# A change to a kernel

A Trainium2 kernel in Tile for eight cores. Each change is traced through the code before it is run; then its result is given, and at the end why.

## The reference

~~~python
import numpy as np
import jax
import jax.numpy as jnp
def _softmax(x, axis=-1):
    return jax.nn.softmax(x, axis=axis)
def _gelu(x):
    return jax.nn.gelu(x, approximate=True)
def _silu(x):
    return jax.nn.silu(x)
def _sigmoid(x):
    return jax.nn.sigmoid(x)
def _layernorm(x, axis=-1, eps=1e-05):
    m = jnp.mean(x, axis=axis, keepdims=True)
    v = jnp.var(x, axis=axis, keepdims=True)
    return (x - m) / jnp.sqrt(v + eps)
def _scatter_add(tgt, idx, src, axis=0):
    return tgt.at[idx].add(src)
def _segment_sum(src, seg, n):
    return jax.ops.segment_sum(src, seg, n)
kernel_name = 'mk_flamingo_gated_d1_seqx_r4_38a899'
def setup_float32(seed: int=0):
    np.random.seed(seed)
    _w = jnp.asarray
    def _rec_inputs():
        import jax
        import jax.numpy as jnp
        _rk = jax.random.key(0)
        x = -0.0003929 + 0.9999 * jax.random.normal(jax.random.fold_in(_rk, 1), (8, 256, 256), jnp.float32)
        _lenS = 256 - jax.random.randint(jax.random.fold_in(_rk, 7), (8,), 0, max(1, 256 // 4) + 1, jnp.int32)
        _lenS2 = 256 - jax.random.randint(jax.random.fold_in(_rk, 8), (8,), 0, max(1, 256 // 4) + 1, jnp.int32)
        _ctx_512P = jax.random.normal(jax.random.fold_in(_rk, 11), (8, 16, 128), jnp.float32)
        _ctx_512c = jax.random.dirichlet(jax.random.fold_in(_rk, 511), 0.3 * jnp.ones((16,), jnp.float32), (8, 256))
        _ctx_512t = jnp.einsum('bsk,bkd->bsd', _ctx_512c, _ctx_512P)
        _ctx_512t = _ctx_512t * jax.lax.rsqrt(jnp.mean(jnp.square(_ctx_512t)) + 1e-12) * 0.953939
        ctx_512 = -1.39393e-06 + 0.999914 * (_ctx_512t + 0.3 * jax.random.normal(jax.random.fold_in(_rk, 611), (8, 256, 128), jnp.float32))
        _g = jax.random.normal(jax.random.fold_in(_rk, 9001), (2, 1), jnp.float32)
        _g = jnp.sign(_g) * jnp.maximum(jnp.abs(_g), 1.0) + (_g == 0) * 1.0
        g_xattn = _g[0]
        g_ffn = _g[1]
        return (x, ctx_512, g_xattn, g_ffn)
    x, ctx_512, g_xattn, g_ffn = _rec_inputs()
    def _L0_xattn_setup():
        import jax, jax.numpy as jnp
        import numpy as np
        HEADS = 16
        D_MODEL = 256
        IMG_MODEL = 128
        D_K = D_MODEL // HEADS
        key = jax.random.key(0)
        ks = jax.random.split(key, 12)
        B, LQ, LKV = (8, 512, 256)
        s_dm = 1.0 / np.sqrt(D_MODEL)
        s_im = 1.0 / np.sqrt(IMG_MODEL)
        return {'q': jax.random.normal(ks[0], (B, LQ, D_MODEL), jnp.float32), 'k': jax.random.normal(ks[1], (B, LKV, IMG_MODEL), jnp.float32), 'v': jax.random.normal(ks[2], (B, LKV, IMG_MODEL), jnp.float32), 'Wq': jax.random.normal(ks[3], (D_MODEL, D_MODEL), jnp.float32) * s_dm, 'bq': jnp.zeros((D_MODEL,), jnp.float32), 'Wk': jax.random.normal(ks[4], (IMG_MODEL, D_MODEL), jnp.float32) * s_im, 'bk': jnp.zeros((D_MODEL,), jnp.float32), 'Wv': jax.random.normal(ks[5], (IMG_MODEL, D_MODEL), jnp.float32) * s_im, 'bv': jnp.zeros((D_MODEL,), jnp.float32), 'Wo': jax.random.normal(ks[6], (D_MODEL, D_MODEL), jnp.float32) * s_dm, 'bo': jnp.zeros((D_MODEL,), jnp.float32)}
    _L0_xattn_all = _L0_xattn_setup()
    _L0_xattn_in = {k: v for k, v in _L0_xattn_all.items() if k in ('Wq', 'bq', 'Wk', 'bk', 'Wv', 'bv', 'Wo', 'bo')}
    del _L0_xattn_all
    def _L0_ffn_setup():
        import jax, jax.numpy as jnp
        import numpy as np
        D_MODEL = 256
        D_FF = 704
        N_EXPERTS = 8
        key = jax.random.key(0)
        k_in, k1, k2, k3 = jax.random.split(key, 4)
        scale = 0.02
        inputs = jax.random.normal(k_in, (4, N_EXPERTS * 512, D_MODEL), dtype=jnp.float32)
        w1 = jax.random.normal(k1, (N_EXPERTS, D_MODEL, D_FF), dtype=jnp.float32) * scale
        w3 = jax.random.normal(k3, (N_EXPERTS, D_MODEL, D_FF), dtype=jnp.float32) * scale
        w2 = jax.random.normal(k2, (N_EXPERTS, D_FF, D_MODEL), dtype=jnp.float32) * scale
        return {'inputs': inputs, 'w1': w1, 'w3': w3, 'w2': w2}
    _L0_ffn_all = _L0_ffn_setup()
    _L0_ffn_in = {k: v for k, v in _L0_ffn_all.items() if k in ('w1', 'w3', 'w2')}
    del _L0_ffn_all
    return {'x': x, 'ctx_512': ctx_512, 'g_xattn': g_xattn, 'g_ffn': g_ffn, 'L0_xattn_Wq': _L0_xattn_in['Wq'], 'L0_xattn_bq': _L0_xattn_in['bq'], 'L0_xattn_Wk': _L0_xattn_in['Wk'], 'L0_xattn_bk': _L0_xattn_in['bk'], 'L0_xattn_Wv': _L0_xattn_in['Wv'], 'L0_xattn_bv': _L0_xattn_in['bv'], 'L0_xattn_Wo': _L0_xattn_in['Wo'], 'L0_xattn_bo': _L0_xattn_in['bo'], 'L0_ffn_w1': _L0_ffn_in['w1'], 'L0_ffn_w3': _L0_ffn_in['w3'], 'L0_ffn_w2': _L0_ffn_in['w2']}
def reference_float32(x, ctx_512, g_xattn, g_ffn, L0_xattn_Wq, L0_xattn_bq, L0_xattn_Wk, L0_xattn_bk, L0_xattn_Wv, L0_xattn_bv, L0_xattn_Wo, L0_xattn_bo, L0_ffn_w1, L0_ffn_w3, L0_ffn_w2):
    import jax
    import jax.numpy as jnp
    def _L0_xattn_ref(q, k, v, Wq, bq, Wk, bk, Wv, bv, Wo, bo):
        import jax, jax.numpy as jnp
        import numpy as np
        HEADS = 16
        D_MODEL = 256
        IMG_MODEL = 128
        D_K = D_MODEL // HEADS
        B, LQ, _ = q.shape
        LKV = k.shape[1]
        qh = (q @ Wq + bq).reshape(B, LQ, HEADS, D_K).transpose(0, 2, 1, 3)
        kh = (k @ Wk + bk).reshape(B, LKV, HEADS, D_K).transpose(0, 2, 1, 3)
        vh = (v @ Wv + bv).reshape(B, LKV, HEADS, D_K).transpose(0, 2, 1, 3)
        scale = 1.0 / np.sqrt(D_K)
        scores = jnp.einsum('bhqd,bhkd->bhqk', qh, kh) * scale
        attn = jax.nn.softmax(scores, axis=-1)
        out = jnp.einsum('bhqk,bhkd->bhqd', attn, vh)
        concat = out.transpose(0, 2, 1, 3).reshape(B, LQ, D_MODEL)
        return concat @ Wo + bo
    def _L0_ffn_ref(inputs, w1, w3, w2):
        import jax, jax.numpy as jnp
        import numpy as np
        D_MODEL = 256
        D_FF = 704
        N_EXPERTS = 8
        B, T, D = inputs.shape
        E = w1.shape[0]
        C = T // E
        x = inputs.reshape(B, E, C, D)
        gate = jnp.einsum('becd,edf->becf', x, w1)
        up = jnp.einsum('becd,edf->becf', x, w3)
        h = jax.nn.silu(gate) * up
        out = jnp.einsum('becf,efd->becd', h, w2)
        return out.reshape(B, T, D)
    x = x + jnp.tanh(g_xattn[0]) * _L0_xattn_ref(_layernorm(x, axis=-1), ctx_512, ctx_512, L0_xattn_Wq, L0_xattn_bq, L0_xattn_Wk, L0_xattn_bk, L0_xattn_Wv, L0_xattn_bv, L0_xattn_Wo, L0_xattn_bo)
    x = x + jnp.tanh(g_ffn[0]) * _L0_ffn_ref(_layernorm(x, axis=-1), L0_ffn_w1, L0_ffn_w3, L0_ffn_w2)
    return x
_drawn_inputs = setup_float32
def setup_float32(seed=0):
    import zlib
    import numpy as np
    out = dict(_drawn_inputs(seed))
    spreads = {'L0_xattn_bq': (0.0, 0.486),
     'L0_xattn_bk': (0.0, 0.8),
     'L0_xattn_bv': (0.0, 0.1),
     'L0_xattn_bo': (0.0, 0.1)}
    factors = {}
    for name, (base, spread) in spreads.items():
        noise = np.random.default_rng([zlib.crc32(name.encode()), seed]).standard_normal(out[name].shape)
        drawn = base * np.exp(spread * noise) if base else spread * noise
        out[name] = jnp.asarray(drawn.astype(out[name].dtype))
    for name, factor in factors.items():
        out[name] = (out[name] * factor).astype(out[name].dtype)
    return out
def setup_inputs():
    return {k: jnp.asarray(v).astype(jnp.bfloat16) for k, v in setup_float32(0).items()}
def reference(**inputs):
    out = reference_float32(**{k: v.astype(jnp.float32) for k, v in inputs.items()})
    return jax.tree.map(lambda v: v.astype(jnp.bfloat16), out)
~~~

## The kernel

This version passes the check below.

~~~python
from concourse import mybir
BF = mybir.dt.bfloat16
F32 = mybir.dt.float32
ALU = mybir.AluOpType
ACT = mybir.ActivationFunctionType
GROUPS = [list(range(8))]
EIGHT = ("core_a", "core_b", "hbm")
def input_shard_spec():
    return {
        "x": (EIGHT, None, None),
        "ctx_512": (EIGHT, None, None),
        "L0_ffn_w1": (EIGHT, None, None),
        "L0_ffn_w3": (EIGHT, None, None),
        "L0_ffn_w2": (EIGHT, None, None),
    }
def kernel(tc, ins, outs):
    nc = tc.nc
    with (
        tc.sbuf_pool(name="const", bufs=1) as cp,
        tc.sbuf_pool(name="work", bufs=2) as wp,
        tc.sbuf_pool(name="pt", bufs=4) as ptp,
        tc.psum_pool(name="ps_s", bufs=2) as pss,
        tc.psum_pool(name="ps_m", bufs=4) as psm,
    ):
        x2r = cp.tile([128, 2, 256], BF, name="x2r")
        xcr = cp.tile([128, 2, 256], BF, name="xcr")
        every = cp.tile([64, 16, 2, 256], BF, name="every")
        with tc.manual_schedule():
            body(tc, nc, ins, outs[0], cp, wp, ptp, pss, psm, x2r, xcr, every)
def body(tc, nc, ins, out, cp, wp, ptp, pss, psm, x2r, xcr, every):
    ones = cp.tile([128, 256], BF, name="ones")
    nc.vector.memset(ones[:], 1.0)
    brow = cp.tile([128, 2, 16, 32], BF, name="brow")
    nc.vector.memset(brow[:], 0.0)
    bv_row = cp.tile([128, 256], BF, name="bv_row")
    nc.vector.memset(bv_row[:], 0.0)
    wk_pad = cp.tile([128, 16, 32], BF, name="wk_pad")
    nc.vector.memset(wk_pad[:, :, 16:32], 0.0)
    wo = cp.tile([128, 3, 256], BF, name="wo")
    nc.vector.memset(wo[:, 2, :], 0.0)
    zeros = cp.tile([128, 272], BF, name="zeros")
    nc.vector.memset(zeros[:], 0.0)
    v_aug = cp.tile([128, 2, 16, 17], BF, name="v_aug")
    nc.vector.memset(v_aug[:, :, :, 16:17], 1.0)
    x_sb = cp.tile([128, 2, 256], BF, name="x_sb")
    nc.sync.dma_start(out=x_sb[:], in_=ins["x"][0, :, :].rearrange("(p t) d -> p t d", t=2))
    ctx_sb = cp.tile([128, 2, 128], BF, name="ctx_sb")
    nc.gpsimd.dma_start(out=ctx_sb[:], in_=ins["ctx_512"][0, :, :].rearrange("(p k) c -> p k c", k=2))
    wq_sb = cp.tile([128, 2, 256], BF, name="wq_sb")
    nc.sync.dma_start(out=wq_sb[:], in_=ins["L0_xattn_Wq"][:, :].rearrange("(k p) c -> p k c", p=128))
    wk_sb = cp.tile([128, 256], BF, name="wk_sb")
    nc.scalar.dma_start(out=wk_sb[:], in_=ins["L0_xattn_Wk"][:, :])
    nc.scalar.preload_act_table(ACT.Exp)
    for i, b in ((1, "L0_xattn_bk"), (0, "L0_xattn_bq")):
        nc.sync.dma_start(out=brow[0:1, i, :, 0:16], in_=ins[b][:].unsqueeze(0).rearrange("o (h i) -> o h i", i=16))
    wv_sb = cp.tile([128, 256], BF, name="wv_sb")
    nc.sync.dma_start(out=wv_sb[:], in_=ins["L0_xattn_Wv"][:, :])
    nc.sync.dma_start(out=wo[:, 0:2, :], in_=ins["L0_xattn_Wo"][:, :].rearrange("(k p) o -> p k o", p=128))
    w1_sb = cp.tile([128, 2, 704], BF, name="w1_sb")
    w3_sb = cp.tile([128, 2, 704], BF, name="w3_sb")
    w2_sb = cp.tile([128, 6, 256], BF, name="w2_sb")
    nc.sync.dma_start(out=w1_sb[:], in_=ins["L0_ffn_w1"][0, :, :].rearrange("(k p) f -> p k f", p=128))
    nc.sync.dma_start(out=w3_sb[:], in_=ins["L0_ffn_w3"][0, :, :].rearrange("(k p) f -> p k f", p=128))
    nc.sync.dma_start(out=w2_sb[:, 0:5, :], in_=ins["L0_ffn_w2"][0, 0:640, :].rearrange("(k p) f -> p k f", p=128))
    nc.sync.dma_start(out=w2_sb[0:64, 5, :], in_=ins["L0_ffn_w2"][0, 640:704, :])
    ident = cp.tile([128, 128], BF, name="ident")
    nc.gpsimd.affine_select(
        out=ident[:], in_=ones[:, 0:128], compare_op=ALU.is_equal, fill=0.0, base=0,
        pattern=[[-1, 128]], channel_multiplier=1,
    )
    wq_pad = cp.tile([128, 2, 16, 32], BF, name="wq_pad")
    nc.gpsimd.memset(wq_pad[:, :, :, 16:32], 0.0)
    mhalf = cp.tile([128, 1], F32, name="mhalf")
    nc.gpsimd.memset(mhalf[:], -0.5)
    g_sb = cp.tile([128, 2], BF, name="g_sb")
    nc.gpsimd.dma_start(out=bv_row[0:1, :], in_=ins["L0_xattn_bv"][:].unsqueeze(0))
    nc.gpsimd.dma_start(out=g_sb[:, 0:1], in_=ins["g_xattn"][:].unsqueeze(0).partition_broadcast(128))
    nc.gpsimd.dma_start(out=wo[0:1, 2, :], in_=ins["L0_xattn_bo"][:].unsqueeze(0))
    tg = cp.tile([128, 2], F32, name="tg")
    warm = psm.tile([128, 256], F32, name="warm", tag="m")
    def warm_up(n):
        for _ in range(n):
            nc.tensor.matmul(warm[:], lhsT=ones[:, 0:128], rhs=ones[:], start=True, stop=True)
    warm_up(11)
    def transposed(src, dst, evac):
        n = src.shape[1] // 128
        ps = psm.tile([128, n, 128], BF, name="ps_t", tag="m")
        for k in range(n):
            nc.tensor.transpose(ps[:, k, :], src[:, k * 128:(k + 1) * 128], ident[:])
        evac(out=dst, in_=ps[:])
    def rstd(var, name, eps=1e-5):
        rs = wp.tile([128, 1], F32, name=name)
        nc.gpsimd.tensor_scalar(out=rs[:], in0=var, scalar1=eps, scalar2=None, op0=ALU.add)
        nc.gpsimd.tensor_tensor(out=rs[:], in0=rs[:], in1=mhalf[:], op=ALU.pow)
        return rs
    ctxT = cp.tile([128, 2, 128], BF, name="ctxT")
    kT = cp.tile([128, 4, 256], BF, name="kT")
    qTs = [cp.tile([128, 4, 128], BF, name=f"qT{t}") for t in range(2)]
    mvs = [cp.tile([128, 2], F32, name=f"mv{t}") for t in range(2)]
    xnTs = [cp.tile([128, 2, 128], BF, name=f"xnT{t}") for t in range(2)]
    wk_l = wk_pad[:].rearrange("p h i -> p (h i)")
    wq_l = wq_pad[:].rearrange("p k h i -> p k (h i)")
    b_l = brow[:].rearrange("p b h i -> p b (h i)")
    rss = [None, None]
    def stats(t):
        st = wp.tile([128, 6], F32, name="st")
        nc.vector.bn_stats(out=st[:], in_=x_sb[:, t, :])
        nc.vector.bn_aggr(out=mvs[t][:], in_=st[:])
        rss[t] = rstd(mvs[t][:, 1:2], "rs")
    def normed(t):
        xn = wp.tile([128, 256], BF, name="xn")
        nc.vector.tensor_scalar(out=xn[:], in0=x_sb[:, t, :], scalar1=mvs[t][:, 0:1], scalar2=rss[t][:], op0=ALU.subtract, op1=ALU.mult)
        return xn
    def keys(c2, evac):
        ps = psm.tile([128, 2, 256], F32, name="ps_k", tag="m")
        for cc in range(2):
            c = c2 * 2 + cc
            nc.tensor.matmul(ps[:, cc, :], lhsT=wk_l[:, c * 128:(c + 1) * 128], rhs=ctxT[:], start=True, stop=False)
            nc.tensor.matmul(ps[:, cc, :], lhsT=b_l[:, 1, c * 128:(c + 1) * 128], rhs=ones[:], start=False, stop=True)
        evac(out=kT[:, c2 * 2:c2 * 2 + 2, :], in_=ps[:])
    def queries(t, c2, evac):
        ps = psm.tile([128, 2, 128], F32, name="ps_q", tag="m")
        for cc in range(2):
            c = c2 * 2 + cc
            nc.tensor.matmul(ps[:, cc, :], lhsT=b_l[:, 0, c * 128:(c + 1) * 128], rhs=ones[:, 0:128], start=True, stop=False)
            for k in range(2):
                nc.tensor.matmul(ps[:, cc, :], lhsT=wq_l[:, k, c * 128:(c + 1) * 128], rhs=xnTs[t][:, k, :], start=False, stop=(k == 1))
        evac(out=qTs[t][:, c2 * 2:c2 * 2 + 2, :], in_=ps[:])
    V, A = nc.vector.tensor_copy, nc.scalar.copy
    stats(0)
    nc.vector.tensor_copy(out=wk_pad[:, :, 0:16], in_=wk_sb[:].rearrange("p (h i) -> p h i", i=16))
    transposed(ctx_sb[:].rearrange("p k c -> p (k c)"), ctxT[:], A)
    warm_up(2)
    keys(0, A)
    nc.vector.tensor_copy(out=wq_pad[:, :, :, 0:16], in_=wq_sb[:].rearrange("p k (h i) -> p k h i", i=16))
    xn0 = normed(0)
    transposed(xn0[:], xnTs[0][:], V)
    stats(1)
    keys(1, V)
    queries(0, 0, A)
    xn1 = normed(1)
    def fill(t, n):
        for _ in range(n):
            nc.tensor.matmul(o_pss[t][:], lhsT=zeros[:, 0:128], rhs=zeros[:], start=False, stop=False)
    def values():
        ps = psm.tile([128, 2, 256], F32, name="ps_v", tag="m")
        for k in range(2):
            nc.tensor.matmul(ps[:, k, :], lhsT=ctxT[:, k, :], rhs=wv_sb[:], start=True, stop=False)
            nc.tensor.matmul(ps[:, k, :], lhsT=ones[:, 0:128], rhs=bv_row[:], start=False, stop=True)
        nc.vector.tensor_copy(out=v_aug[:, :, :, 0:16], in_=ps[:].rearrange("p k (h i) -> p k h i", i=16))
    pts = {}
    o_pss = {}
    def scores(n):
        t, c2, jp = n // 4, n // 2 % 2, n % 2
        s_ps = pss.tile([128, 2, 2, 2, 128], F32, name="s_ps", tag="s")
        for cc in range(2):
            for kc in range(2):
                for jj in range(2):
                    j, c = jp * 2 + jj, c2 * 2 + cc
                    nc.tensor.matmul(
                        s_ps[:, jj, cc, kc, :],
                        lhsT=kT[32 * j:32 * j + 16, c, kc * 128:(kc + 1) * 128],
                        rhs=qTs[t][32 * j:32 * j + 16, c, :], start=True, stop=True,
                    )
        pt = ptp.tile([128, 2, 2, 2, 128], BF, name="pt")
        nc.scalar.activation(out=pt[:], in_=s_ps[:], func=ACT.Exp, scale=0.25)
        pts[n] = pt
    def weighted(n, extra=0):
        t, c2, jp = n // 4, n // 2 % 2, n % 2
        if n % 4 == 0:
            o_ps = psm.tile([128, 16, 17], F32, name="o_ps", tag="m")
            nc.tensor.matmul(o_ps[:], lhsT=zeros[:, 0:128], rhs=zeros[:], start=True, stop=False)
            o_pss[t] = o_ps
        o_ps = o_pss[t]
        fill(t, extra)
        for jj in range(2):
            for cc in range(2):
                h = (c2 * 2 + cc) * 4 + jp * 2 + jj
                for kc in range(2):
                    nc.tensor.matmul(
                        o_ps[:, h, :], lhsT=pts[n][:, jj, cc, kc, :], rhs=v_aug[:, kc, h, :],
                        start=False, stop=(n % 4 == 3 and jj == 1 and cc == 1 and kc == 1),
                    )
    def normalise(t):
        o_ps = o_pss[t]
        rl = wp.tile([128, 16], F32, name="rl")
        nc.vector.reciprocal(out=rl[:], in_=o_ps[:, :, 16])
        on = wp.tile([128, 16, 16], BF, name="on")
        nc.vector.tensor_tensor(out=on[:], in0=o_ps[:, :, 0:16], in1=rl[:].unsqueeze(2).to_broadcast([128, 16, 16]), op=ALU.mult)
        oT = wp.tile([128, 2, 128], BF, name="oT")
        transposed(on[:].rearrange("p h i -> p (h i)"), oT[:], nc.vector.tensor_copy)
        return oT
    def project_bias():
        y_ps = psm.tile([128, 256], F32, name="y_ps", tag="m")
        nc.tensor.matmul(y_ps[:], lhsT=ones[:, 0:128], rhs=wo[:, 2, :], start=True, stop=False)
        return y_ps
    def project(t, oT, y_ps):
        for c in range(2):
            nc.tensor.matmul(y_ps[:], lhsT=oT[:, c, :], rhs=wo[:, c, :], start=False, stop=(c == 1))
        x2 = wp.tile([128, 256], BF, name="x2")
        total = wp.tile([128, 1], F32, name="total")
        nc.vector.scalar_tensor_tensor(
            out=x2[:], in0=y_ps[:], scalar=tg[:, 0:1], in1=x_sb[:, t, :], op0=ALU.mult, op1=ALU.add, accum_out=total[:],
        )
        xc = wp.tile([128, 256], BF, name="xc")
        nc.vector.tensor_scalar(out=xc[:], in0=x2[:], scalar1=256.0, scalar2=total[:], op0=ALU.mult, op1=ALU.subtract)
        a = cc_.remote_dma_broadcast_einops(xcr[:, t, :], xc[:], remote_sem=cc_.sems[3 * t], rearrange="R (S i) d -> S (R i) d")
        b = cc_.remote_dma_broadcast_einops(x2r[:, t, :], x2[:], remote_sem=cc_.sems[3 * t + 1], rearrange="R (S i) d -> S (R i) d")
        return a, b
    hs = [cp.tile([128, 768], BF, name=f"h{t}") for t in range(2)]
    F0 = (0, 384)
    FN = (384, 320)
    def ffn_in(t, evac):
        sq = wp.tile([128, 256], BF, name="sq")
        var = wp.tile([128, 1], F32, name="var")
        nc.scalar.activation(out=sq[:], in_=xcr[:, t, :], func=ACT.Square, scale=1.0 / 16.0, accum_out=var[:])
        rs = rstd(var[:], "rsf", 65536e-5)
        xT = wp.tile([128, 2, 128], BF, name="xTf")
        transposed(xcr[:, t, :], xT[:], evac)
        return rs, xT
    def gate(rs):
        scal = wp.tile([128, 1], F32, name="scal")
        nc.gpsimd.tensor_tensor(out=scal[:], in0=rs[:], in1=tg[:, 1:2], op=ALU.mult)
        return scal
    def ffn_up(t, xT):
        ps = [[None, None], [None, None]]
        for q in range(2):
            f0, n = F0[q], FN[q]
            for i, w in enumerate((w1_sb, w3_sb)):
                if q == 0:
                    p = pss.tile([128, 1024], F32, name="gu_ps", tag="s")
                else:
                    p = psm.tile([128, 512], F32, name="gu_ps", tag="m")
                ps[q][i] = p
                for k in range(2):
                    nc.tensor.matmul(p[:, 0:n], lhsT=xT[:, k, :], rhs=w[:, k, f0:f0 + n], start=(k == 0), stop=(k == 1))
        return ps
    def ffn_mid(t, rs, ps):
        h = hs[t]
        for q in range(2):
            f0, n = F0[q], FN[q]
            g_ps, u_ps = ps[q]
            sg = wp.tile([128, 384], BF, name="sg")
            nc.scalar.activation(out=sg[:, 0:n], in_=g_ps[:, 0:n], func=ACT.Silu, scale=rs[:])
            nc.vector.tensor_tensor(out=h[:, f0:f0 + n], in0=sg[:, 0:n], in1=u_ps[:, 0:n], op=ALU.mult)
    def ffn_turn(t):
        hT = wp.tile([128, 6, 128], BF, name="hT")
        for q in range(2):
            transposed(hs[t][:, q * 384:(q + 1) * 384], hT[:, q * 3:q * 3 + 3, :], A if q == 0 else V)
        return hT
    def ffn_out(t, hT, scal):
        f_ps = psm.tile([128, 256], F32, name="f_ps", tag="m")
        for f in range(6):
            nc.tensor.matmul(f_ps[:], lhsT=hT[:, f, :], rhs=w2_sb[:, f, :], start=(f == 0), stop=(f == 5))
        res = wp.tile([128, 256], BF, name="res")
        nc.vector.scalar_tensor_tensor(out=res[:], in0=f_ps[:], scalar=scal[:], in1=x2r[:, t, :], op0=ALU.mult, op1=ALU.add)
        inc = cc_.remote_dma_broadcast_einops(every[:, :, t, :], res[:], remote_sem=cc_.sems[3 * t + 2], repeat="R (b i) d -> S (b R) i d", sizes={"b": 8})
        return inc
    def store(t):
        nc.sync.dma_start(
            out=out[:, :, :].flatten().rearrange("(p i t d) -> t p i d", p=64, i=16, t=2)[t],
            in_=every[:, :, t, :],
        )
    with tc.collective(replica_groups=GROUPS, shared_outs=[xcr[:], x2r[:], every[:]], sems=6) as cc_:
        scores(0)
        scores(1)
        queries(0, 1, V)
        values()
        scores(2)
        transposed(xn1[:], xnTs[1][:], V)
        weighted(0)
        scores(3)
        nc.gpsimd.dma_start(out=g_sb[:, 1:2], in_=ins["g_ffn"][:].unsqueeze(0).partition_broadcast(128))
        nc.scalar.activation(out=tg[:, 0:1], in_=g_sb[:, 0:1], func=ACT.Tanh)
        queries(1, 0, V)
        queries(1, 1, V)
        weighted(1)
        scores(4)
        weighted(2)
        nc.scalar.activation(out=tg[:, 1:2], in_=g_sb[:, 1:2], func=ACT.Tanh)
        scores(5)
        weighted(3)
        nc.gpsimd.memset(w2_sb[64:128, 5, :], 0.0)
        for t in range(2):
            nc.gpsimd.memset(hs[t][:, 704:768], 0.0)
        y_ps = project_bias()
        weighted(4, 2)
        scores(6)
        oT = normalise(0)
        weighted(5, 2)
        scores(7)
        ia, ib = project(0, oT, y_ps)
        weighted(6, 3)
        y_ps = project_bias()
        fill(1, 2)
        weighted(7)
        nc.scalar.preload_act_table(ACT.Silu)
        cc_.wait_inc(cc_.sems[0], ia, acquire=[xcr[:, 0, :]])
        oT = normalise(1)
        rsA, xTA = ffn_in(0, A)
        ja, jb = project(1, oT, y_ps)
        gA = ffn_up(0, xTA)
        scalA = gate(rsA)
        cc_.wait_inc(cc_.sems[1], ib, acquire=[x2r[:, 0, :]])
        ffn_mid(0, rsA, gA)
        cc_.wait_inc(cc_.sems[3], ja, acquire=[xcr[:, 1, :]])
        rsB, xTB = ffn_in(1, V)
        hTA = ffn_turn(0)
        gB = ffn_up(1, xTB)
        inc0 = ffn_out(0, hTA, scalA)
        scalB = gate(rsB)
        ffn_mid(1, rsB, gB)
        hTB = ffn_turn(1)
        cc_.wait_inc(cc_.sems[2], inc0, acquire=[every[:, :, 0, :]])
        cc_.wait_inc(cc_.sems[4], jb, acquire=[x2r[:, 1, :]])
        inc1 = ffn_out(1, hTB, scalB)
        store(0)
        cc_.wait_inc(cc_.sems[5], inc1, acquire=[every[:, :, 1, :]])
    store(1)
~~~

## The check

Each version is built for the chip and then run in the instruction-level simulator with its race detector on. The run must end, and the outputs must be finite and agree with the reference within bounds. A version can fail by a data race, a semaphore race, a deadlock, NaN or inf, wrong values, a read of memory that it has not written, or a refusal by the build. The simulator fills memory that was never written with NaN and refuses most reads of bytes that still belong to an earlier tile. Tile gives a tile its slot at its first write; tiles of one tag take their slots in the order in which the code first writes them, while other ready work may be reordered; a deadlock over slots is found when the kernel is built.

## Change 1, to the kernel above

~~~diff
--- before.py
+++ after.py
@@ -1,10 +1,12 @@
 from concourse import mybir
+from concourse.libnrt import ArmIdentity, get_dma_mask_from_physical
 BF = mybir.dt.bfloat16
 F32 = mybir.dt.float32
 ALU = mybir.AluOpType
 ACT = mybir.ActivationFunctionType
 GROUPS = [list(range(8))]
 EIGHT = ("core_a", "core_b", "hbm")
+PLACE = {a.logical: a.pa for a in (ArmIdentity(k, n=128) for k in range(128))}
 def input_shard_spec():
     return {
         "x": (EIGHT, None, None),
@@ -24,10 +26,10 @@
     ):
         x2r = cp.tile([128, 2, 256], BF, name="x2r")
         xcr = cp.tile([128, 2, 256], BF, name="xcr")
-        every = cp.tile([64, 16, 2, 256], BF, name="every")
+        stages = [nc.dram_tensor(f"stage{t}", [8, 8, 16, 256], BF) for t in range(2)]
         with tc.manual_schedule():
-            body(tc, nc, ins, outs[0], cp, wp, ptp, pss, psm, x2r, xcr, every)
-def body(tc, nc, ins, out, cp, wp, ptp, pss, psm, x2r, xcr, every):
+            body(tc, nc, ins, outs[0], cp, wp, ptp, pss, psm, x2r, xcr, stages)
+def body(tc, nc, ins, out, cp, wp, ptp, pss, psm, x2r, xcr, stages):
     ones = cp.tile([128, 256], BF, name="ones")
     nc.vector.memset(ones[:], 1.0)
     brow = cp.tile([128, 2, 16, 32], BF, name="brow")
@@ -254,14 +256,24 @@
             nc.tensor.matmul(f_ps[:], lhsT=hT[:, f, :], rhs=w2_sb[:, f, :], start=(f == 0), stop=(f == 5))
         res = wp.tile([128, 256], BF, name="res")
         nc.vector.scalar_tensor_tensor(out=res[:], in0=f_ps[:], scalar=scal[:], in1=x2r[:, t, :], op0=ALU.mult, op1=ALU.add)
-        inc = cc_.remote_dma_broadcast_einops(every[:, :, t, :], res[:], remote_sem=cc_.sems[3 * t + 2], repeat="R (b i) d -> S (b R) i d", sizes={"b": 8})
-        return inc
+        send_home(res[:], stages[t], cc_.sems[3 * t + 2])
+    def send_home(src, stage, sem):
+        for arm in tc.SwitchCoreId([mybir.EngineType.Pool], n=128):
+            me = arm.logical % 8
+            pa = PLACE[arm.logical - me]
+            mask = get_dma_mask_from_physical(arm.pa.phys, pa.phys)
+            cc_.remote_dma(
+                stage[:, me, :, :].rearrange("b i d -> (b i) d") if False else stage[:, me, :, :], src,
+                remote_sem=sem, pid=pa.pnc, routing_id=arm.pa.rid, dma_engine_mask=mask,
+            )
+            if me == 0:
+                cc_.wait_inc(sem, 128, acquire=[stage[:]])
     def store(t):
         nc.sync.dma_start(
             out=out[:, :, :].flatten().rearrange("(p i t d) -> t p i d", p=64, i=16, t=2)[t],
-            in_=every[:, :, t, :],
+            in_=stages[t][:].rearrange("b e i d -> (b e) i d"),
         )
-    with tc.collective(replica_groups=GROUPS, shared_outs=[xcr[:], x2r[:], every[:]], sems=6) as cc_:
+    with tc.collective(replica_groups=GROUPS, shared_outs=[xcr[:], x2r[:], *(st[:] for st in stages)], sems=6) as cc_:
         scores(0)
         scores(1)
         queries(0, 1, V)
@@ -307,13 +319,11 @@
         rsB, xTB = ffn_in(1, V)
         hTA = ffn_turn(0)
         gB = ffn_up(1, xTB)
-        inc0 = ffn_out(0, hTA, scalA)
         scalB = gate(rsB)
         ffn_mid(1, rsB, gB)
+        ffn_out(0, hTA, scalA)
         hTB = ffn_turn(1)
-        cc_.wait_inc(cc_.sems[2], inc0, acquire=[every[:, :, 0, :]])
         cc_.wait_inc(cc_.sems[4], jb, acquire=[x2r[:, 1, :]])
-        inc1 = ffn_out(1, hTB, scalB)
+        ffn_out(1, hTB, scalB)
         store(0)
-        cc_.wait_inc(cc_.sems[5], inc1, acquire=[every[:, :, 1, :]])
     store(1)
~~~

### Trace

1. Hunks in order.
 - Imports `ArmIdentity` and `get_dma_mask_from_physical`; adds `PLACE`, a table from logical core to physical address for 128 cores.
 - `every` (SBUF, [64,16,2,256]) goes. Two DRAM tensors `stage0` and `stage1`, each [8,8,16,256] BF, come in, and `body` takes `stages`.
 - `ffn_out` ends in `send_home` instead of a broadcast and returns nothing.
 - `send_home` is new: a Pool switch over 128 arms, one `cc_.remote_dma` per arm, and a wait for 128 only where `me == 0`. It uses `sems[2]` and `sems[5]`.
 - `store` reads `stages[t]`; `shared_outs` lists the stages.
 - In the tail, `ffn_out(0, ...)` moves behind `ffn_mid(1, ...)`, and the unconditional waits on `sems[2]` and `sems[5]` disappear.

2. Space. `every` took 16·2·256·2 = 16384 bytes per partition and is gone; the stages are in DRAM. SBUF use only shrinks, so this closes.

3. Index map. Does the stage hold the rows in the order that the store expects? The old destination partition was `(b R)`, b slow and sender R fast. The new one is `stage[:, me, :, :]`, indexed [b, i, d], and the store reads `"b e i d -> (b e) i d"`, so p = 8·b + e. Sender 0, b = 0, i = 0 gives p = 0. Sender 3, b = 4, i = 5 gives p = 35, i = 5. Sender 7, b = 7, i = 15 gives p = 63, i = 15. The source row is 16·b + i: 0, 69 and 127. `out` row p·32 + 2i + t is batch b, token 32·e + 2i + t, matching the old map. The values are in the right places, on the core that receives them.

4. Shapes of the remote copy. The source is `res[:]`, [128,256]; the destination is [8,16,256]. Both hold 32768 elements in the same walking order. The destination's b step is 8·16·256 = 32768 elements and its i step is 256, so (b i) is not a single stride; the dead branch `... if False else stage[:, me, :, :]` skips that merge. Whether `remote_dma` accepts unequal ranks is not visible in the printed lines. The source takes partitions from dim 0 only, as it should. A build refusal remains a possibility, not a finding.

5. Semaphore count on the receiver. All eight arms, me = 0 to 7, address `PLACE[arm.logical - me]`, which is core 0 for logical 0..7. The Trainium skill's DMA page says that a DMA's completion adds up to 16 and that only the full count means all data landed. Eight senders give 8·16 = 128, the full total, so partial progress of one sender cannot stand in for another. Turn 0 uses `sems[2]` and turn 1 `sems[5]`; they do not mix. No semaphore race is seen here.

6. Hang? Core 0's Pool stops at `cc_.wait_inc(sem, 128, ...)` inside `ffn_out(0)`. Before it, Pool has issued core 0's own send and, in code order, `gate(rsB)`. The other senders need their `f_ps`, `hTA`, `scalA` and `x2r[:, 0]`, whose broadcasts core 0 issued in `project(0)`. The broadcasts for t = 1 also precede, through `project(1)`. So no sender waits for anything behind core 0's wait. On cores 1 to 7 no wait exists on `sems[2]` or `sems[5]`, and no increment reaches them. No hang follows from this order of sends and waits.

7. The moved `ffn_out(0)`. Do the PSUM slots still turn over? Tag "m", four slots: two tiles of `hTA`, two of `gB` (q = 1), then `f_ps`, then two of `hTB`, then `f_ps`. `ffn_mid` writes no PSUM, so this order is unchanged. `f_ps` reuses the first `hTA` tile's slot, evacuated by A; the two `hTB` tiles take the second `hTA` slot and the first `gB` slot, whose reader is `ffn_mid(1)`, which depends on none of them. No cycle exists. `res` has two buffers and two uses, and `x2r[:, 0, :]` is acquired earlier through `sems[1]`. This closes.

8. Who writes the bytes that the store reads? The line `in_=stages[t][:].rearrange("b e i d -> (b e) i d")` is outside any switch, and `nc.sync.dma_start` there runs on every core.
 - Core 0: its `stage0` is written by eight senders, slices e = 0..7, and `acquire=[stage[:]]` covers it after 128.
 - Core 1: its arm has me = 1 and pa = PLACE[0]. The data goes to slice 1 of core 0's stage. No line writes core 1's own stage.
 - Core 4: likewise, slice 4 of core 0's stage.
 - Core 7: likewise, slice 7 of core 0's stage.
 Before the change, each core's `every` was filled by the broadcast's S destinations and guarded by a wait on each core.

9. Could the stage be one shared DRAM buffer? The call names a destination core by `pid=pa.pnc` and `routing_id`, so the tensor name is resolved on that core, and a separate copy per core is implied. Even a single copy would not help: cores 1 to 7 have no wait, so their stores would be unordered with the eight writes. Either reading leaves seven stores without valid input.

10. What do those seven stores carry? `nc.dram_tensor(f"stage{t}", ...)` has no initial data, and no memset or local DMA touches it. The simulator fills never-written memory with NaN. A plain bf16 copy passes those bytes on, so `out` on cores 1 to 7 gets 64·16·256 NaNs for t = 0 and the same for t = 1. Every element of those seven outputs is NaN. Core 0's row mapping is right by step 3.

11. Does a line excuse it? Only if core 0's copy of `out` alone is compared, and if an unwritten DRAM read is not itself refused. No printed line says so; the outputs must be finite, and the store writes `out` on all eight cores. `send_home` evidently assumes that one copy counts.

12. Race on core 0's read. The acquire is on Pool and the store on sync; the acquire names the entire `stage[:]`, so the store has an acquired access to depend on. The store at t = 1 follows the second acquire in the same manner. The conditional arm's treatment is not printed and is not guessed at.

13. Weighing. Slots and row mapping hold. The fault that holds on every schedule is step 8: seven cores store a stage that nobody fills there. It should surface as NaN in those outputs, or, closely beside it, as a refused read of unwritten memory. A build refusal over the unequal ranks in step 4 would come earlier but is only possible. A pass needs the unprinted condition of step 11. The forecast is NaN.

Verdict before the run: it produces NaN or inf (chance of passing: 27 in 100).

### Result

The version produced NaN or inf.

~~~text
concourse.bass_interp.WorkerFailure: Worker process crashed during simulation: 2 (exit code 1), 3 (exit code 1), 4 (exit code 1), 5 (exit code 1), 6 (exit code 1), 7 (exit code 1), 8 (exit code 1)
Worker 2 raised bass_rust.NonfiniteError: stage0 has 262144 nan elements, 100%
(The other workers' errors are in this exception's `raised`, and on stderr.)
~~~

## Why change 1 failed

Another version passed the same check. Against the failing version:

~~~diff
--- before.py
+++ after.py
@@ -256,18 +256,21 @@
             nc.tensor.matmul(f_ps[:], lhsT=hT[:, f, :], rhs=w2_sb[:, f, :], start=(f == 0), stop=(f == 5))
         res = wp.tile([128, 256], BF, name="res")
         nc.vector.scalar_tensor_tensor(out=res[:], in0=f_ps[:], scalar=scal[:], in1=x2r[:, t, :], op0=ALU.mult, op1=ALU.add)
-        send_home(res[:], stages[t], cc_.sems[3 * t + 2])
-    def send_home(src, stage, sem):
-        for arm in tc.SwitchCoreId([mybir.EngineType.Pool], n=128):
+        send_home(t, res[:], stages[t], cc_.sems[3 * t + 2])
+    def send_home(t, src, stage, sem):
+        for arm in tc.SwitchCoreId([mybir.EngineType.Pool, mybir.EngineType.SP], n=128):
             me = arm.logical % 8
             pa = PLACE[arm.logical - me]
             mask = get_dma_mask_from_physical(arm.pa.phys, pa.phys)
             cc_.remote_dma(
-                stage[:, me, :, :].rearrange("b i d -> (b i) d") if False else stage[:, me, :, :], src,
+                stage[:, me, :, :], src,
                 remote_sem=sem, pid=pa.pnc, routing_id=arm.pa.rid, dma_engine_mask=mask,
             )
             if me == 0:
-                cc_.wait_inc(sem, 128, acquire=[stage[:]])
+                cc_.wait_inc(sem, sum(
+                    get_dma_mask_from_physical(PLACE[arm.logical + r].phys, pa.phys).bit_count() for r in range(8)
+                ), acquire=[stage[:]])
+                store(t)
     def store(t):
         nc.sync.dma_start(
             out=out[:, :, :].flatten().rearrange("(p i t d) -> t p i d", p=64, i=16, t=2)[t],
@@ -325,5 +328,3 @@
         hTB = ffn_turn(1)
         cc_.wait_inc(cc_.sems[4], jb, acquire=[x2r[:, 1, :]])
         ffn_out(1, hTB, scalB)
-        store(0)
-    store(1)
~~~

The message names `stage0` with 262144 NaN elements, 100%. The buffer `[8, 8, 16, 256]` holds 8·8·16·256 = 262144, so that worker's whole copy was never written. Every arm sends with `pa = PLACE[arm.logical - me]`, where `me = arm.logical % 8`. Logical cores 0 to 7 therefore all address core 0, and nothing writes the stage on cores 1 to 7. Yet `store(0)` and `store(1)` stand outside the switch, so those cores read `in_=stages[t][:]` too. The join pads their count to the 128 announced in the `me == 0` arm, so their store does not hang. Workers 2 to 8 are likely cores 1 to 7; worker 1 is not in the list. The deciding rule is the check's NaN fill of unwritten memory; the addressing is in the code.

The repair deletes both outer stores, calls `store(t)` under `if me == 0` and adds `mybir.EngineType.SP` to the switch. That cures the cause: only the receiving core reads a stage. The new count, a sum of `bit_count()`, is a separate edit; the masks' values are not printed, so whether 128 was right is not run.

The passing version never stores on the seven cores, so their copies of `out` are likely unused. On a chip those stores would copy stale DRAM into such unused copies, and only the checker objects.

The trace in hindsight. Steps 8 and 10 decided it, and 64·16·256 = 262144 matches the message. Step 10 goes too far in putting the NaNs in `out` for both turns: the error names `stage0`, so the NaN was caught in the stage, and no copy into `out` is shown.

Step 6 is false in "Core 0's Pool stops at `cc_.wait_inc(sem, 128, ...)`": the call only declares a gain and holds no engine. Its "no wait exists" on cores 1 to 7, repeated in step 9, is false as well: a store after the join waits for the largest count, to which the join pads those arms. That padding also makes step 6's "no increment reaches them" false. Step 12's "The acquire is on Pool" fails likewise.

Step 5's "8·16 = 128, the full total" was a guess from local DMA; the repair sums mask bits.

Settled: the passing version keeps the unequal ranks of step 4, so the builder takes them. It stores only where `me == 0`, so step 11's unprinted condition, that one copy counts, likely holds.

To carry over. When an all-core broadcast becomes a send to one core, check that every later reader of the destination runs only on that core, since the other cores' copies of the buffer stay unwritten.
